# Closing batch-norm and layer-norm phase: the last graph's squared-deviation sum moved later, and the per-graph mean subtraction moved from the Vector engine to GpSimd with a deeper pipeline

A Trainium2 kernel in raw Bass, reviewed for correctness before it was run.

## The reference

~~~python
import numpy as np
import jax
import jax.numpy as jnp
def _softmax(x, axis=-1):
    return jax.nn.softmax(x, axis=axis)
def _gelu(x):
    return jax.nn.gelu(x, approximate=True)
def _silu(x):
    return jax.nn.silu(x)
def _sigmoid(x):
    return jax.nn.sigmoid(x)
def _layernorm(x, axis=-1, eps=1e-05):
    m = jnp.mean(x, axis=axis, keepdims=True)
    v = jnp.var(x, axis=axis, keepdims=True)
    return (x - m) / jnp.sqrt(v + eps)
def _scatter_add(tgt, idx, src, axis=0):
    return tgt.at[idx].add(src)
def _segment_sum(src, seg, n):
    return jax.ops.segment_sum(src, seg, n)
kernel_name = 'mk_adj_resnorm_d4_adj_r2_531361'
def setup_inputs(seed: int=0):
    np.random.seed(seed)
    _w = jnp.asarray
    def _rec_inputs():
        import jax
        import jax.numpy as jnp
        _gk = jax.random.key(seed)
        x = -0.000929 + 1 * jax.random.normal(jax.random.fold_in(_gk, 1), (8, 2048, 64), jnp.float32)
        _a = jax.random.bernoulli(jax.random.fold_in(_gk, 2), 0.000976562, (8, 2048, 2048))
        _a = jnp.logical_or(_a, jnp.eye(2048, dtype=bool))
        _af = _a.astype(jnp.float32)
        _af = _af * jax.random.uniform(jax.random.fold_in(_gk, 3), (8, 2048, 2048), jnp.float32, 0.05, 1)
        adj = _af
        _nm = jnp.ones((8, 2048), dtype=bool)
        nodemask = jnp.where(_nm, 1.0, 0.0).astype(jnp.float32)
        return (x, adj, nodemask)
    x, adj, nodemask = _rec_inputs()
    def _L0_gnn_setup():
        import jax, jax.numpy as jnp
        import numpy as np
        B, N, C, R = (4, 2048, 64, 16)
        EPS = 1e-12
        key = jax.random.key(seed)
        k_x, k_w, k_u = jax.random.split(key, 3)
        x = jax.random.normal(k_x, (B, N, C), dtype=jnp.float32)
        W = jax.random.uniform(k_w, (B, N, N), dtype=jnp.float32)
        U = 0.01 * jax.random.normal(k_u, (N, R), dtype=jnp.float32)
        w_scale = jnp.asarray(1.0, dtype=jnp.float32)
        return {'x': x, 'W': W, 'U': U, 'w_scale': w_scale}
    _L0_gnn_all = _L0_gnn_setup()
    _L0_gnn_in = {k: v for k, v in _L0_gnn_all.items() if k in ('U', 'w_scale')}
    del _L0_gnn_all
    def _L1_gnn_setup():
        import jax, jax.numpy as jnp
        import numpy as np
        NORM = 1.0
        def _glorot(key, shape):
            fan_in, fan_out = shape
            lim = float(np.sqrt(6.0 / (fan_in + fan_out)))
            return jax.random.uniform(key, shape, jnp.float32, -lim, lim)
        def _gcn_layer(h, adj, W, b):
            msg = h @ W + b
            agg = jnp.einsum('bij,bjd->bid', adj, msg) / NORM
            return jax.nn.relu(agg)
        key = jax.random.key(seed)
        ks = jax.random.split(key, 12)
        B, N = (8, 1024)
        latent, hidden, out_dim = (64, 128, 64)
        inp = {'latent_features': jax.random.normal(ks[0], (B, N, latent), jnp.float32), 'adjacency_matrix': jax.random.uniform(ks[1], (B, N, N), jnp.float32), 'node_mask': jnp.ones((B, N, 1), jnp.float32), 'W0': _glorot(ks[2], (latent, hidden)), 'b0': jnp.zeros((hidden,), jnp.float32), 'W1': _glorot(ks[3], (hidden, hidden)), 'b1': jnp.zeros((hidden,), jnp.float32), 'W2': _glorot(ks[4], (hidden, hidden)), 'b2': jnp.zeros((hidden,), jnp.float32), 'Wout': _glorot(ks[5], (hidden, out_dim)), 'bout': jnp.zeros((out_dim,), jnp.float32)}
        return inp
    _L1_gnn_all = _L1_gnn_setup()
    _L1_gnn_in = {k: v for k, v in _L1_gnn_all.items() if k in ('W0', 'b0', 'W1', 'b1', 'W2', 'b2', 'Wout', 'bout')}
    del _L1_gnn_all
    def _L2_gnn_setup():
        import jax, jax.numpy as jnp
        import numpy as np
        B, N, F_IN, F_OUT = (128, 256, 64, 64)
        key = jax.random.key(seed)
        k1, k2, k3, k4 = jax.random.split(key, 4)
        stdv = 1.0 / np.sqrt(F_OUT)
        inp = jax.random.normal(k1, (B, N, F_IN), dtype=jnp.float32)
        adj = jax.random.uniform(k2, (B, N, N), dtype=jnp.float32)
        weight = jax.random.uniform(k3, (F_IN, F_OUT), minval=-stdv, maxval=stdv, dtype=jnp.float32)
        bias = jax.random.uniform(k4, (F_OUT,), minval=-stdv, maxval=stdv, dtype=jnp.float32)
        return {'input': inp, 'adj': adj, 'weight': weight, 'bias': bias}
    _L2_gnn_all = _L2_gnn_setup()
    _L2_gnn_in = {k: v for k, v in _L2_gnn_all.items() if k in ('weight', 'bias')}
    del _L2_gnn_all
    def _L3_gnn_setup():
        import jax, jax.numpy as jnp
        import numpy as np
        B, N, D_IN, D_OUT = (16, 1024, 64, 64)
        BN_EPS = 1e-05
        key = jax.random.key(seed)
        k_x, k_adj, k_len, k_w = jax.random.split(key, 4)
        x = jax.random.normal(k_x, (B, N, D_IN), dtype=jnp.float32)
        adj_matrix = jax.random.uniform(k_adj, (B, N, N), dtype=jnp.float32)
        lengths = jax.random.randint(k_len, (B,), N // 2, N + 1)
        mask = (jnp.arange(N)[None, :] < lengths[:, None]).astype(jnp.float32)
        weight = jax.random.normal(k_w, (D_IN, D_OUT), dtype=jnp.float32) * np.sqrt(2.0 / (D_IN + D_OUT))
        bias = jnp.zeros((D_OUT,), dtype=jnp.float32)
        gamma = jnp.ones((D_OUT,), dtype=jnp.float32)
        beta = jnp.zeros((D_OUT,), dtype=jnp.float32)
        return {'x': x, 'adj_matrix': adj_matrix, 'mask': mask, 'weight': weight, 'bias': bias, 'gamma': gamma, 'beta': beta}
    _L3_gnn_all = _L3_gnn_setup()
    _L3_gnn_in = {k: v for k, v in _L3_gnn_all.items() if k in ('weight', 'bias', 'gamma', 'beta')}
    del _L3_gnn_all
    return {'x': x, 'adj': adj, 'nodemask': nodemask, 'L0_gnn_U': _L0_gnn_in['U'], 'L0_gnn_w_scale': _L0_gnn_in['w_scale'], 'L1_gnn_W0': _L1_gnn_in['W0'], 'L1_gnn_b0': _L1_gnn_in['b0'], 'L1_gnn_W1': _L1_gnn_in['W1'], 'L1_gnn_b1': _L1_gnn_in['b1'], 'L1_gnn_W2': _L1_gnn_in['W2'], 'L1_gnn_b2': _L1_gnn_in['b2'], 'L1_gnn_Wout': _L1_gnn_in['Wout'], 'L1_gnn_bout': _L1_gnn_in['bout'], 'L2_gnn_weight': _L2_gnn_in['weight'], 'L2_gnn_bias': _L2_gnn_in['bias'], 'L3_gnn_weight': _L3_gnn_in['weight'], 'L3_gnn_bias': _L3_gnn_in['bias'], 'L3_gnn_gamma': _L3_gnn_in['gamma'], 'L3_gnn_beta': _L3_gnn_in['beta']}
def reference(x, adj, nodemask, L0_gnn_U, L0_gnn_w_scale, L1_gnn_W0, L1_gnn_b0, L1_gnn_W1, L1_gnn_b1, L1_gnn_W2, L1_gnn_b2, L1_gnn_Wout, L1_gnn_bout, L2_gnn_weight, L2_gnn_bias, L3_gnn_weight, L3_gnn_bias, L3_gnn_gamma, L3_gnn_beta):
    import jax
    import jax.numpy as jnp
    def _L0_gnn_ref(x, W, U, w_scale):
        import jax, jax.numpy as jnp
        import numpy as np
        B, N, C, R = (4, 2048, 64, 16)
        EPS = 1e-12
        Ws = 0.5 * (W + jnp.swapaxes(W, -1, -2))
        A = jax.nn.sigmoid(U @ U.T)
        K = Ws * A[None, :, :]
        deg = jnp.maximum(K.sum(axis=-1), EPS)
        d = jax.lax.rsqrt(deg)
        K = K * d[:, :, None] * d[:, None, :]
        return w_scale * jnp.einsum('bnm,bmc->bnc', K, x)
    def _L1_gnn_ref(latent_features, adjacency_matrix, node_mask, W0, b0, W1, b1, W2, b2, Wout, bout):
        import jax, jax.numpy as jnp
        import numpy as np
        NORM = 1.0
        def _glorot(key, shape):
            fan_in, fan_out = shape
            lim = float(np.sqrt(6.0 / (fan_in + fan_out)))
            return jax.random.uniform(key, shape, jnp.float32, -lim, lim)
        def _gcn_layer(h, adj, W, b):
            msg = h @ W + b
            agg = jnp.einsum('bij,bjd->bid', adj, msg) / NORM
            return jax.nn.relu(agg)
        h = _gcn_layer(latent_features, adjacency_matrix, W0, b0)
        h = _gcn_layer(h, adjacency_matrix, W1, b1)
        h = _gcn_layer(h, adjacency_matrix, W2, b2)
        return (h @ Wout + bout) * node_mask
    def _L2_gnn_ref(input, adj, weight, bias):
        import jax, jax.numpy as jnp
        import numpy as np
        B, N, F_IN, F_OUT = (128, 256, 64, 64)
        support = jnp.einsum('bnf,fo->bno', input, weight)
        out = jnp.einsum('bmn,bmo->bno', adj, support)
        return out + bias
    def _L3_gnn_ref(x, adj_matrix, mask, weight, bias, gamma, beta):
        import jax, jax.numpy as jnp
        import numpy as np
        B, N, D_IN, D_OUT = (16, 1024, 64, 64)
        BN_EPS = 1e-05
        y = jnp.matmul(adj_matrix, x) + x
        y = jnp.matmul(y, weight) + bias
        norm = jnp.linalg.norm(y, axis=2, keepdims=True)
        y = y / jnp.maximum(norm, 1e-12)
        m = mask[..., None]
        cnt = jnp.sum(mask)
        mean = jnp.sum(y * m, axis=(0, 1)) / cnt
        var = jnp.sum((y - mean) ** 2 * m, axis=(0, 1)) / cnt
        y = ((y - mean) / jnp.sqrt(var + BN_EPS) * gamma + beta) * m
        return jax.nn.relu(y)
    x = _layernorm(x + _L0_gnn_ref(x, adj, L0_gnn_U, L0_gnn_w_scale), axis=-1)
    x = _layernorm(x + _L1_gnn_ref(x, adj, nodemask[..., None], L1_gnn_W0, L1_gnn_b0, L1_gnn_W1, L1_gnn_b1, L1_gnn_W2, L1_gnn_b2, L1_gnn_Wout, L1_gnn_bout), axis=-1)
    x = _layernorm(x + _L2_gnn_ref(x, adj, L2_gnn_weight, L2_gnn_bias), axis=-1)
    x = _layernorm(x + _L3_gnn_ref(x, adj, nodemask, L3_gnn_weight, L3_gnn_bias, L3_gnn_gamma, L3_gnn_beta), axis=-1)
    return x
_drawn_inputs = setup_inputs
def setup_inputs(seed=0):
    import zlib
    import numpy as np
    out = dict(_drawn_inputs(seed))
    spreads = {'L1_gnn_b0': (0.0, 0.1),
     'L1_gnn_b1': (0.0, 0.1),
     'L1_gnn_b2': (0.0, 0.1),
     'L1_gnn_bout': (0.0, 0.1),
     'L3_gnn_bias': (0.0, 0.711),
     'L3_gnn_gamma': (1.0, 0.2),
     'L3_gnn_beta': (0.0, 0.1)}
    factors = {'L0_gnn_U': 64.0}
    for name, (base, spread) in spreads.items():
        noise = np.random.default_rng([zlib.crc32(name.encode()), seed]).standard_normal(out[name].shape)
        drawn = base * np.exp(spread * noise) if base else spread * noise
        out[name] = jnp.asarray(drawn.astype(out[name].dtype))
    for name, factor in factors.items():
        out[name] = (out[name] * factor).astype(out[name].dtype)
    return out
~~~

## The kernel before

This version passed the check below.

Parts that the change does not touch are left out, as marked.

~~~python
import concourse.bass as bass
from concourse import mybir
from contextlib import ExitStack
F32 = mybir.dt.float32
F16 = mybir.dt.float16
BF16 = mybir.dt.bfloat16
ALU = mybir.AluOpType
ACT = mybir.ActivationFunctionType
AX = mybir.AxisListType
P = 128
B, N, C, H = 8, 2048, 64, 128
T = N // P
TP = T // 2
W = 512
HALF = T // 2
Q = N // W
TQ = W // P
R = 16
NC_ = T * C
LAYERS = 3
LN_EPS = 1e-5
DEG_EPS = 1e-12
BN_EPS = 1e-5
NORM_FLOOR = 1e-12
def build(nc, x_in, adj, mask_in, ut, wscale, w0, w1, w2, wout, l2w, l3w, b0, b1, b2, bout, l2b, l3b,
          gamma, beta, ident_in, fold_in, pick_in, out):
    ctx = ExitStack()
    with ctx:
        def sb(name, shape, dt=F32):
            return ctx.enter_context(nc.sbuf_tensor(name, shape, dt))
        def sem(name):
            return ctx.enter_context(nc.semaphore(name))
        def sems(name, n):
            return [sem(f"{name}{i}") for i in range(n)]
        y_all = nc.dram_tensor("y_all", (B, P, NC_), F32).ap()
        x3_all = nc.dram_tensor("x3_all", (B, P, NC_), F32).ap()
        at = sb("at", [P, 2, T, N], F16)
        pair = sb("pair", [P, 2, 2, N], F16)
        col_ring = sb("col_ring", [P, Q, TQ, P])
        row_ring = sb("row_ring", [P, Q, W])
        y = sb("y", [P, NC_])
        gate = sb("gate", [P, 2, W])
        rows = sb("rows", [P, 2, W])
        ht = sb("ht", [P, N])
        x = sb("x", [P, NC_])
        y_sum = sb("y_sum", [P, B * C])
        y_sqs = sb("y_sqs", [P, B * C])
# ... lines 48 to 81 left out
        acc = ctx.enter_context(nc.psum_tensor("acc", [P, Q, W], F32))
        side = ctx.enter_context(nc.psum_tensor("side", [P, 2, 2, W], F32))
# ... lines 84 to 98 left out
        k_done = sems("k_done", Q)
        k_summed = sem("k_summed")
        k_used = sems("k_used", Q)
        row_hi = sems("row_hi", Q)
        row_lo = sems("row_lo", Q)
        deg_sum = sem("deg_sum")
        deg_done = sem("deg_done")
        d_done = sem("d_done")
        v_done = sem("v_done")
        slot_used = sems("slot_used", 2)
        at_used = sem("at_used")
        prod = sem("prod")
        evac = sem("evac")
        proj = sem("proj")
        hid_mm = sem("hid_mm")
        msg_mm = sem("msg_mm")
        msg_f = sem("msg_f")
        msg_hi = sem("msg_hi")
        msg_lo = sem("msg_lo")
        agg = sem("agg")
        relu = sem("relu")
        wd_done = sem("wd_done")
        e_scaled = sem("e_scaled")
        y_masked = sem("y_masked")
        y_summed = sem("y_summed")
        y_shift = sem("y_shift")
        y_diff = sem("y_diff")
        y_diff2 = sem("y_diff2")
        y_diff2m = sem("y_diff2m")
        y_stats = sem("y_stats")
        e_sum = sem("e_sum")
        res_step = sem("res_step")
        res_done = sem("res_done")
        cent_sum = sem("cent_sum")
        cent_mean = sem("cent_mean")
        cent_x = sem("cent_x")
        e_sq = sem("e_sq")
        e_var = sem("e_var")
        e_veps = sem("e_veps")
        e_inverse = sem("e_inverse")
        e_newton = sem("e_newton")
        e_rstd = sem("e_rstd")
        e_x = sem("e_x")
        x_hi = sem("x_hi")
        x_lo = sem("x_lo")
        y_bias = sem("y_bias")
        y_sq = sem("y_sq")
        y_var = sem("y_var")
        y_floor = sem("y_floor")
        y_rstd = sem("y_rstd")
        y_done = sem("y_done")
        y_out = sem("y_out")
        x3_out = sem("x3_out")
        fy_in = sems("fy_in", B)
        fx_in = sems("fx_in", B)
        f_dve = sem("f_dve")
        sums_ready = sem("sums_ready")
        sums_mm = sem("sums_mm")
        var_inverse = sem("var_inverse")
        var_root = sem("var_root")
        shift_ready = sem("shift_ready")
        z_scaled = sem("z_scaled")
        z_shifted = sem("z_shifted")
        z_masked = sem("z_masked")
        z_step = sem("z_step")
        z_centred = sem("z_centred")
        z_sq = sem("z_sq")
        z_var = sem("z_var")
        z_inverse = sem("z_inverse")
        z_root = sem("z_root")
        z_newton = sem("z_newton")
        z_out = sem("z_out")
        f_out = sem("f_out")
        csum = part[:, 0, :]
        all_ones = w2s
        EPI = 3
        HC = HALF * C
        def half(ap, h):
            return ap[:, h * HC:(h + 1) * HC]
        def tiles(ap, h):
            return half(ap, h).rearrange("p (t c) -> p t c", c=C)
        def spread(ap, h):
            return ap[:, h * HALF:(h + 1) * HALF].unsqueeze(2).broadcast_to([P, HALF, C])
        def over_tiles(ap, n, w):
            return ap.unsqueeze(1).broadcast_to([P, n, w])
        def at_q(part_, i, q):
            return at[:, part_, bass.ds(i, 1), q * W:(q + 1) * W].rearrange("p a w -> p (a w)")
        def natural(e, h):
            bank = acc[:, h, :] if e == 3 else turn[:, h, :]
            return bank.rearrange("p (t c) -> p t c", c=C)
        def ring_block(s, q):
            return row_ring[:, q, :] if s == 0 else col_ring[:, q, :, :].rearrange("p t c -> p (t c)")
        PRODS = Q - 1 + Q
        N_CONSTS = 6 + 6 + 2 + 5 + 1 + 1
        W0_STEP = 10
        U_STEPS = W0_STEP + 3 * 4 + 3
        MEANS, INVERSE, ROOT, NEWTON = [9 * C + k * 2 * T for k in range(4)]
        OPEN = 1
        OPEN_K = 2
        def start_at_one(eng, *opened):
            for s in opened:
                eng.sem_inc(s, OPEN)
        block = ctx.enter_context(nc.Block())
        @block.sync
        def _(sp):
            def blocks(b, i, col_free, row_free):
                for q in range(Q):
                    for free, count in col_free:
                        sp.wait_ge(free[q], count)
                    sp.dma_start(col_ring[:, q, :, :],
                                 adj[bass.ds(b, 1), q * W:(q + 1) * W, bass.ds(i * P, P)]
                                 .rearrange("a (t p) c -> p (a t) c", p=P)).then_inc(col_in[q], 16)
                    for free, count in row_free:
                        sp.wait_ge(free[q], count)
                    sp.dma_start(row_ring[:, q, :], row_block(b, i, q)).then_inc(row_in[q], 16)
            def row_block(b, i, q):
                return adj[bass.ds(b, 1), bass.ds(i * P, P), q * W:(q + 1) * W].rearrange("a p c -> p (a c)")
            with sp.Fori(0, B) as b:
                last = [(row_lo, b * T + OPEN)]
                blocks(b, 0, last, last)
                sp.wait_ge(x3_out, (b + 1) * 16)
                sp.wait_ge(x_lo, b * 6 + OPEN)
                sp.dma_start(x[:, :], x_in[bass.ds(b, 1), :, :].rearrange("a p n -> p (a n)")).then_inc(x_in_done, 16)
                with sp.Fori(1, T) as i:
                    blocks(b, i, [(turned, b * T + i + OPEN)], [(row_used, b * T + i + OPEN)])
                for s in range(2):
                    for q in range(Q):
                        sp.wait_ge((row_used if s == 0 else turned)[q], (b + 1) * T + OPEN)
                        sp.dma_start(ring_block(s, q), row_block(b, s, q)).then_inc((row_in if s == 0 else col_in)[q], 16)
                with sp.Fori(1, TP) as jj:
                    for s in range(2):
                        for q in range(Q):
                            sp.wait_ge(row_lo[q], b * T + jj * 2 + s - 1 + OPEN)
                            sp.dma_start(ring_block(s, q), row_block(b, jj * 2 + s, q))\
                              .then_inc((row_in if s == 0 else col_in)[q], 16)
            yf = at[:, 0, 0:8, :].rearrange("p a n -> p (a n)").bitcast(F32)
            xf = at[:, 0, 8:16, :].rearrange("p a n -> p (a n)").bitcast(F32)
            sp.wait_ge(y_out, 16 * (B + 1))
            sp.wait_ge(x3_out, 16 * (B + 1))
            sp.wait_ge(at_used, B * T + T)
            for b in range(B):
                sp.dma_start(yf[:, b * NC_:(b + 1) * NC_], y_all[b]).then_inc(fy_in[b], 16)
            for b in range(B):
                sp.dma_start(xf[:, b * NC_:(b + 1) * NC_], x3_all[b]).then_inc(fx_in[b], 16)
            for b in range(B):
                sp.wait_ge(z_out, b + 1)
                sp.dma_start(out[b], xf[:, b * NC_:(b + 1) * NC_]).then_inc(f_out, 16)
            sp.wait_ge(f_out, 16 * B)
        @block.tensor
        def _(pe):
# ... lines 249 to 264 left out
            def project(e, weights, c):
                k = C if e == 0 else P
                for t in range(c * TQ, (c + 1) * TQ):
                    mm = nc.tensor.matmul(natural(e, t // HALF)[:, t % HALF, :], ht[0:k, t * P:(t + 1) * P],
                                          weights, start=True, stop=True)
                if c % 2:
# ... lines 271 to 275 left out
            def hidden(b, c):
                pe.wait_ge(evac, (b * 4 + 1) * Q + c + 1)
                nc.tensor.matmul(uu[:, c % 2, :], w0s[:, :], ht[:, c * W:(c + 1) * W], start=True, stop=True)\
                  .then_inc(hid_mm, 1)
            def messages(b, k, c):
# ... lines 281 to 284 left out
                for t in range(TQ):
                    a = (c * TQ + t) * P
                    mm = nc.tensor.matmul(turn[:, c % 2, t * H:(t + 1) * H], ht[:, a:a + P], (w1s, w2s)[k - 1][:, :],
                                          start=True, stop=True)
                mm.then_inc(msg_mm, 1)
# ... lines 290 to 458 left out
            pe.wait_ge(sums_ready, 1)
            nc.tensor.matmul(acc[:, 0, 0:C + 1], all_ones[:, :], ht[:, 0:C + 1], start=True, stop=True).then_inc(sums_mm, 1)
            pe.wait_ge(sums_ready, 2)
            nc.tensor.matmul(acc[:, 1, 0:C], all_ones[:, :], ht[:, 2 * C:3 * C], start=True, stop=True).then_inc(sums_mm, 1)
        @block.scalar
        def _(act):
# ... lines 465 to 503 left out
            def evacuate(b, e, c):
# ... lines 505 to 515 left out
                rows_ = slice(0, C if e == 0 else P)
                nc.scalar.activation(ht[rows_, c * W:(c + 1) * W], acc[rows_, c, :], ACT.Copy).then_inc(evac, 1)
            def rectify(b, k, c):
                if k == 0:
                    act.wait_ge(hid_mm, b * Q + c + 1)
                else:
                    act.wait_ge(agg, (b * LAYERS + k) * Q + c + 1)
                nc.scalar.activation(ht[:, c * W:(c + 1) * W], uu[:, c % 2, :] if k == 0 else acc[:, c, :],
                                     ACT.Relu).then_inc(relu, 1)
            def message_high(b, k, c):
# ... lines 526 to 610 left out
            for g in range(P // R):
                act.dma_start(ht[g * R:(g + 1) * R, :], ut).then_inc(u_in, 16)
            for dst, src in ((ident, ident_in), (fold, fold_in), (w1s, w1), (w2s, w2), (wouts, wout), (mask, mask_in)):
                act.dma_start(dst[:, :], src).then_inc(consts_in, 16)
# ... lines 615 to 638 left out
            stats(B - 1)
            xf = at[:, 0, 8:16, :].rearrange("p a n -> p (a n)").bitcast(F32)
            sqf = at[:, 1, 0:8, :].rearrange("p a n -> p (a n)").bitcast(F32)
            act.wait_ge(var_inverse, 1)
            nc.scalar.activation(ht[:, 4 * C:5 * C], ht[:, 3 * C:4 * C], ACT.Sqrt).then_inc(var_root, 1)
            def z_squares(b):
                act.wait_ge(z_centred, b + 1)
                nc.scalar.activation(sqf[:, b * NC_:(b + 1) * NC_], xf[:, b * NC_:(b + 1) * NC_], ACT.Square)\
                  .then_inc(z_sq, 1)
            z_squares(0)
            for b in range(B):
# ... lines 650 to 652 left out
                w = b % 2 * T
                nc.scalar.activation(ht[:, ROOT + w:ROOT + w + T], ht[:, INVERSE + w:INVERSE + w + T], ACT.Sqrt)\
                  .then_inc(z_root, 1)
        @block.vector
        def _(dve):
# ... lines 658 to 682 left out
            def mean_x(b):
# ... lines 684 to 686 left out
                dve.wait_ge(cent_sum, b + 1)
                nc.vector.tensor_scalar(mean[:, :], mean[:, :], -1.0 / C, None, ALU.mult).then_inc(cent_mean, 1)
                dve.wait_ge(cent_mean, b + 1)
            def norm(b, e, rows_between=False):
                nth = b * 2 * EPI + 2 * e + 1
                def scaled(h):
# ... lines 693 to 695 left out
                    elif e == 1:
                        m = mask[:, bass.ds(b * T + h * HALF, HALF)].unsqueeze(2).broadcast_to([P, HALF, C])
                        nc.vector.tensor_tensor(tiles(tmp, h), natural(e, h), m, ALU.mult).then_inc(e_scaled, 1)
                def summed(h):
# ... lines 700 to 767 left out
            def message(b, k, c):
                n = (b * 2 + k - 1) * Q + c
                dve.wait_ge(msg_mm, n + 1)
                nc.vector.tensor_tensor(rows[:, c % 2, :].rearrange("p (t h) -> p t h", h=H),
                                        turn[:, c % 2, :].rearrange("p (t h) -> p t h", h=H),
                                        over_tiles(bias[:, k - 1, :], TQ, H), ALU.add).then_inc(msg_f, 1)
                dve.wait_ge(msg_f, n + 1)
                dve.wait_ge(msg_hi, n + 1)
# ... lines 776 to 789 left out
            def y_sums(b):
                dve.wait_ge(y_masked, b + 1)
                sums = y_sum[:, bass.ds(b * C, C)]
                nc.vector.tensor_reduce(sums, sq.rearrange("p (t c) -> p c t", c=C), AX.X, ALU.add).then_inc(y_summed, 1)
                dve.wait_ge(y_summed, b + 1)
                nc.vector.scalar_tensor_tensor(y_mean, sums, -1.0, over[:, bass.ds(b, 1)].broadcast_to([P, C]),
                                               ALU.mult, ALU.mult).then_inc(y_shift, 1)
            def y_squares(b):
                sq_tiles = sq.rearrange("p (t c) -> p t c", c=C)
                dve.wait_ge(y_diff2, b + 1)
                nc.vector.tensor_tensor(sq_tiles, sq_tiles, mask[:, bass.ds(b * T, T)].unsqueeze(2).broadcast_to([P, T, C]),
                                        ALU.mult).then_inc(y_diff2m, 1)
                dve.wait_ge(y_diff2m, b + 1)
                nc.vector.tensor_reduce(y_sqs[:, bass.ds(b * C, C)], sq.rearrange("p (t c) -> p c t", c=C), AX.X, ALU.add)\
                  .then_inc(y_stats, 1)
            def layers_0_to_2(b, with_stats=False):
                with dve.Fori(2, TP) as jj:
# ... lines 807 to 822 left out
                if with_stats:
                    y_squares(b - 1)
                for q in range(Q):
                    row_low(b, 0, 0, q)
# ... lines 827 to 832 left out
            def layer_3(b, more):
                if more:
                    for s in range(2):
                        stripe(b + 1, 0, s, first=True, start=(s == 0))
                    mean_x(b + 1)
                for h in range(2):
                    dve.wait_ge(proj, b * 8 + 6 + h + 1)
                    if h == 0:
                        dve.wait_ge(y_out, (b + 1) * 16)
                    nc.vector.tensor_tensor(tiles(y, h), natural(3, h), over_tiles(cbias[:, 2, :], HALF, C),
                                            ALU.add).then_inc(y_bias, 1)
                if more:
                    stripe(b + 1, 1, 0)
                for h in range(2):
                    r = rstd[:, 0, h * HALF:(h + 1) * HALF]
                    dve.wait_ge(y_sq, b * 2 + h + 1)
                    nc.vector.tensor_reduce(r, tiles(tmp, h), AX.X, ALU.add).then_inc(y_var, 1)
                    dve.wait_ge(y_var, b * 2 + h + 1)
                    nc.vector.tensor_scalar(r, r, NORM_FLOOR ** 2, None, ALU.max).then_inc(y_floor, 1)
                if more:
                    stripe(b + 1, 1, 1)
                for h in range(2):
                    dve.wait_ge(y_rstd, b * 2 + h + 1)
                    nc.vector.tensor_tensor(tiles(y, h), tiles(y, h), spread(rstd[:, 1, :], h), ALU.mult)\
                      .then_inc(y_done, 1)
            start_at_one(dve, *row_used, *row_lo, *at_lo, k_done[1], k_done[3], x_lo, y_bias)
            u = [0]
            def u_next(ins):
                u[0] += 1
                ins.then_inc(u_step, 1)
                dve.wait_ge(u_step, u[0])
            u_next(nc.vector.memset(ones[:, :], 1.0))
            u_next(nc.vector.memset(half_neg[:, :], -0.5))
            dve.wait_ge(u_in, (1 + P // R) * 16)
            h1 = xs[:, :, :].rearrange("p t c -> p (t c)").bitcast(BF16)
            rounded = (h1, gate[:, :, :].rearrange("p a w -> p (a w)").bitcast(BF16))
            u_next(nc.vector.tensor_copy(h1, ht[:, :]))
            for lr in range(2):
                u_next(nc.vector.scalar_tensor_tensor(k_slot[:, lr, :], h1, pick[:, 2 * lr:2 * lr + 1], ht[:, :],
                                                      ALU.mult, ALU.add))
            for lr in range(2):
                u_next(nc.vector.tensor_copy(rounded[lr], k_slot[:, lr, :]))
            for lr, dst in ((0, ul), (1, ur)):
                u_next(nc.vector.scalar_tensor_tensor(dst[:, :], rounded[lr], pick[:, 2 * lr + 1:2 * lr + 2],
                                                      k_slot[:, lr, :], ALU.mult, ALU.add))
            dve.wait_ge(consts_in, N_CONSTS * 16)
            u_next(nc.vector.tensor_tensor(w0s[:, :], w0s[:, :], w0row, ALU.subtract))
            for w in (wouts[:, :], l2ws[:, :], cbias[:, 0, :], cbias[:, 1, :]):
                u_next(nc.vector.tensor_reduce(csum[:, 0:1], w, AX.X, ALU.add))
                u_next(nc.vector.tensor_scalar(csum[:, 1:2], csum[:, 0:1], -1.0 / C, None, ALU.mult))
                u_next(nc.vector.tensor_scalar(w, w, csum[:, 1:2], None, ALU.add))
            u_next(nc.vector.tensor_reduce(count[:, :], mask[:, :].rearrange("p (b t) -> p b t", t=T), AX.X, ALU.add))
            u_next(nc.vector.tensor_scalar(over[:, :], count[:, :], 1.0, None, ALU.max))
            u_next(nc.vector.reciprocal(over[:, :], over[:, :]))
            assert u[0] == U_STEPS
            mean_x(0)
            for jj in range(2):
                for s in range(2):
                    stripe(0, jj, s, first=(jj == 0), start=(jj + s == 0))
            layers_0_to_2(0)
            with dve.Fori(1, B) as b:
                layer_3(b - 1, True)
                layers_0_to_2(b, True)
            layer_3(B - 1, False)
            nc.vector.memset(all_ones[:, :], 1.0).then_inc(const_made, 1)
            y_sums(B - 1)
            y_squares(B - 1)
            yf = at[:, 0, 0:8, :].rearrange("p a n -> p (a n)").bitcast(F32)
            xf = at[:, 0, 8:16, :].rearrange("p a n -> p (a n)").bitcast(F32)
            sqf = at[:, 1, 0:8, :].rearrange("p a n -> p (a n)").bitcast(F32)
            work = at[:, 1, 8:10, :].rearrange("p a n -> p (a n)").bitcast(F32)
            step = [0]
            def link(ins):
                step[0] += 1
                ins.then_inc(f_dve, 1)
                dve.wait_ge(f_dve, step[0])
            def by_graph(ap):
                return ap.rearrange("p (b c) -> p b c", c=C)
            def over_channels(ap):
                return ap.unsqueeze(2).broadcast_to([P, B, C])
            means, rest, about, other = [work[:, k * B * C:(k + 1) * B * C] for k in range(4)]
            dve.wait_ge(y_stats, B)
            dve.wait_ge(at_used, B * T + T)
            link(nc.vector.tensor_reduce(ht[:, 0:C], y_sum[:, :].rearrange("p (b c) -> p c b", c=C), AX.X, ALU.add))
            nc.vector.tensor_reduce(ht[:, C:C + 1], count[:, :], AX.X, ALU.add).then_inc(sums_ready, 1)
            link(nc.vector.tensor_tensor(by_graph(means), by_graph(y_sum[:, :]), over_channels(over[:, :]), ALU.mult))
            link(nc.vector.tensor_tensor(by_graph(other), by_graph(means), over_channels(count[:, :]), ALU.mult))
            link(nc.vector.tensor_tensor(rest, y_sum[:, :], other, ALU.subtract))
            one_over, mu, var = ht[:, 8 * C:8 * C + 1], ht[:, 6 * C:7 * C], ht[:, 3 * C:4 * C]
            dve.wait_ge(sums_mm, 1)
            link(nc.vector.reciprocal(one_over, acc[:, 0, C:C + 1]))
            link(nc.vector.tensor_scalar(mu, acc[:, 0, 0:C], one_over, None, ALU.mult))
            link(nc.vector.tensor_tensor(by_graph(about), by_graph(means), over_tiles(mu, B, C), ALU.subtract))
            link(nc.vector.tensor_tensor(by_graph(other), by_graph(about), over_channels(count[:, :]), ALU.mult))
            link(nc.vector.scalar_tensor_tensor(other, rest, 2.0, other, ALU.mult, ALU.add))
            link(nc.vector.tensor_tensor(other, other, about, ALU.mult))
            link(nc.vector.tensor_tensor(other, other, y_sqs[:, :], ALU.add))
            nc.vector.tensor_reduce(ht[:, 2 * C:3 * C], other.rearrange("p (b c) -> p c b", c=C), AX.X, ALU.add)\
              .then_inc(sums_ready, 1)
            dve.wait_ge(sums_mm, 2)
            link(nc.vector.tensor_scalar(var, acc[:, 1, 0:C], one_over, BN_EPS, ALU.mult, ALU.add))
            nc.vector.reciprocal(var, var).then_inc(var_inverse, 1)
            root, newton = ht[:, 4 * C:5 * C], ht[:, 5 * C:6 * C]
            dve.wait_ge(var_root, 1)
            link(nc.vector.reciprocal(newton, root))
            link(nc.vector.tensor_tensor(newton, newton, var, ALU.mult))
            link(nc.vector.tensor_tensor(root, root, newton, ALU.add))
            scale, shift = ht[:, 4 * C:5 * C], ht[:, 7 * C:8 * C]
            link(nc.vector.scalar_tensor_tensor(scale, root, 0.5, cbias[:, 3, :], ALU.mult, ALU.mult))
            link(nc.vector.tensor_tensor(shift, mu, scale, ALU.mult))
            nc.vector.tensor_tensor(shift, cbias[:, 4, :], shift, ALU.subtract).then_inc(shift_ready, 1)
            def graph(ap, b):
                return ap[:, b * NC_:(b + 1) * NC_]
            def graph_tiles(ap, b):
                return graph(ap, b).rearrange("p (t c) -> p t c", c=C)
            def z_scale(b):
                dve.wait_ge(fy_in[b], 16)
                nc.vector.tensor_tensor(graph_tiles(yf, b), graph_tiles(yf, b), over_tiles(scale, T, C), ALU.mult)\
                  .then_inc(z_scaled, 1)
            def z_centre(b):
                m = ht[:, MEANS + b % 2 * T:MEANS + (b % 2 + 1) * T]
                dve.wait_ge(fx_in[b], 16)
                dve.wait_ge(z_masked, b + 1)
                nc.vector.scalar_tensor_tensor(graph(xf, b), graph(yf, b), 0.0, graph(xf, b), ALU.max, ALU.add)\
                  .then_inc(z_step, 1)
                dve.wait_ge(z_step, 3 * b + 1)
                nc.vector.tensor_reduce(m, graph_tiles(xf, b), AX.X, ALU.add).then_inc(z_step, 1)
                dve.wait_ge(z_step, 3 * b + 2)
                nc.vector.tensor_scalar(m, m, -1.0 / C, None, ALU.mult).then_inc(z_step, 1)
                dve.wait_ge(z_step, 3 * b + 3)
                nc.vector.tensor_tensor(graph_tiles(xf, b), graph_tiles(xf, b), m.unsqueeze(2).broadcast_to([P, T, C]),
                                        ALU.add).then_inc(z_centred, 1)
            def z_deviation(b):
                r = ht[:, INVERSE + b % 2 * T:INVERSE + (b % 2 + 1) * T]
                dve.wait_ge(z_sq, b + 1)
                nc.vector.tensor_reduce(r, graph_tiles(sqf, b), AX.X, ALU.add).then_inc(z_var, 1)
                dve.wait_ge(z_var, 2 * b + 1)
                nc.vector.tensor_scalar(r, r, 1.0 / C, LN_EPS, ALU.mult, ALU.add).then_inc(z_var, 1)
                dve.wait_ge(z_var, 2 * b + 2)
                nc.vector.reciprocal(r, r).then_inc(z_inverse, 1)
            def z_finish(b):
                w = b % 2 * T
                r, root, newton = [ht[:, k + w:k + w + T] for k in (INVERSE, ROOT, NEWTON)]
                dve.wait_ge(z_root, b + 1)
                nc.vector.reciprocal(newton, root).then_inc(z_newton, 1)
                dve.wait_ge(z_newton, 3 * b + 1)
                nc.vector.tensor_tensor(newton, newton, r, ALU.mult).then_inc(z_newton, 1)
                dve.wait_ge(z_newton, 3 * b + 2)
                nc.vector.tensor_tensor(root, root, newton, ALU.add).then_inc(z_newton, 1)
                dve.wait_ge(z_newton, 3 * b + 3)
                nc.vector.scalar_tensor_tensor(graph_tiles(xf, b), graph_tiles(xf, b), 0.5,
                                               root.unsqueeze(2).broadcast_to([P, T, C]), ALU.mult, ALU.mult)\
                  .then_inc(z_out, 1)
            z_scale(0)
            z_scale(1)
            for b in range(B):
                z_centre(b)
                if b + 2 < B:
                    z_scale(b + 2)
                if b >= 1:
                    z_finish(b - 1)
                z_deviation(b)
            z_finish(B - 1)
        @block.gpsimd
        def _(pool):
            def k_even(n, s, q):
                pool.wait_ge(row_used[q], n + 1 + OPEN)
                pool.wait_ge(gated[q], n + 1 + OPEN)
                k = k_slot[:, s, q * W:(q + 1) * W]
                nc.gpsimd.tensor_tensor(k, k, gate[:, 0, :], ALU.mult).then_inc(k_done[q], 1)
            start_at_one(pool, k_done[0], k_done[2])
            pool.wait_ge(u_step, 2)
            def scaled(b, jj, s):
                n = b * T + jj * 2 + s
                di = d[:, bass.ds(jj * 2 + s, 1)]
                pool.wait_ge(deg_done, n + 1)
                nc.gpsimd.tensor_tensor(di, deg[:, s, 1:2], half_neg[:, 0:1], ALU.pow).then_inc(d_done, 1)
                pool.wait_ge(d_done, n + 1)
                pool.wait_ge(x_in_done, (b + 1) * 16)
                pool.wait_ge(k_used[3], n - 1 + OPEN_K)
                nc.gpsimd.tensor_tensor(v[:, s, :], x[:, bass.ds((jj * 2 + s) * C, C)],
                                        di.broadcast_to([P, C]), ALU.mult).then_inc(v_done, 1)
            def stripe(b, jj, s, start=False):
                n = b * T + jj * 2 + s
                k_even(n, s, 0)
                if not start:
                    scaled(b, jj - 1 + s, 1 - s)
                k_even(n, s, 2)
            def residual(b, e):
                pool.wait_ge(x_lo, b * 6 + 2 * e + OPEN)
                all_x = x[:, :].rearrange("p (t c) -> p t c", c=C)
                bias_e = over_tiles(cbias[:, e - 1, :], T, C)
                if e == 1:
                    nc.gpsimd.tensor_tensor(sq_tiles, bias_e, spread_mask(b), ALU.mult).then_inc(res_step, 1)
                    pool.wait_ge(res_step, b + 1)
                    nc.gpsimd.tensor_tensor(x[:, :], x[:, :], sq, ALU.add).then_inc(res_done, 1)
                    pool.wait_ge(res_done, b * 2 + 1)
                else:
                    nc.gpsimd.tensor_tensor(all_x, all_x, bias_e, ALU.add).then_inc(res_done, 1)
            def spread_mask(b):
                return mask[:, bass.ds(b * T, T)].unsqueeze(2).broadcast_to([P, T, C])
            sq_tiles = sq.rearrange("p (t c) -> p t c", c=C)
            y_tiles = y[:, :].rearrange("p (t c) -> p t c", c=C)
            def stats(b):
                pool.wait_ge(y_done, b * 2 + 2)
                nc.gpsimd.tensor_tensor(sq_tiles, y_tiles, spread_mask(b), ALU.mult).then_inc(y_masked, 1)
                pool.wait_ge(y_shift, b + 1)
                nc.gpsimd.tensor_tensor(sq_tiles, y_tiles, over_tiles(y_mean, T, C), ALU.add).then_inc(y_diff, 1)
            def layers_0_to_2(b, with_stats=False):
                with pool.Fori(2, TP) as jj:
                    for s in range(2):
                        stripe(b, jj, s)
                scaled(b, TP - 1, 1)
                residual(b, 1)
                if with_stats:
                    stats(b - 1)
                residual(b, 2)
            def layer_3(b, more):
                if more:
                    for s in range(2):
                        stripe(b + 1, 0, s, start=(s == 0))
                    stripe(b + 1, 1, 0)
                for h in range(2):
                    r = slice(h * HALF, (h + 1) * HALF)
                    pool.wait_ge(y_floor, b * 2 + h + 1)
                    nc.gpsimd.tensor_tensor(rstd[:, 1, r], rstd[:, 0, r], half_neg[:, :], ALU.pow).then_inc(y_rstd, 1)
                if more:
                    stripe(b + 1, 1, 1)
            for jj in range(2):
                for s in range(2):
                    stripe(0, jj, s, start=(jj + s == 0))
            layers_0_to_2(0)
            with pool.Fori(1, B) as b:
                layer_3(b - 1, True)
                layers_0_to_2(b, True)
            layer_3(B - 1, False)
            stats(B - 1)
            yf = at[:, 0, 0:8, :].rearrange("p a n -> p (a n)").bitcast(F32)
            pool.wait_ge(shift_ready, 1)
            for b in range(B):
                z = yf[:, b * NC_:(b + 1) * NC_].rearrange("p (t c) -> p t c", c=C)
                pool.wait_ge(z_scaled, b + 1)
                nc.gpsimd.tensor_tensor(z, z, over_tiles(ht[:, 7 * C:8 * C], T, C), ALU.add).then_inc(z_shifted, 1)
                pool.wait_ge(z_shifted, b + 1)
                nc.gpsimd.tensor_tensor(z, z, spread_mask(b), ALU.mult).then_inc(z_masked, 1)
def kernel(x, adj, nodemask, L0_gnn_U, L0_gnn_w_scale, L1_gnn_W0, L1_gnn_b0, L1_gnn_W1, L1_gnn_b1, L1_gnn_W2,
           L1_gnn_b2, L1_gnn_Wout, L1_gnn_bout, L2_gnn_weight, L2_gnn_bias, L3_gnn_weight, L3_gnn_bias,
           L3_gnn_gamma, L3_gnn_beta):
    import numpy as np
    import concourse.bacc as bacc
    from concourse.bass_utils import run_bass_kernel_spmd
    products = [(0, 0), (0, 1), (1, 0), (1, 1), (0, 2), (2, 0), (1, 2), (2, 1)]
    pick = np.zeros((P, 4), np.float32)
    for g, sides in enumerate(products):
        for side, part in enumerate(sides):
            pick[g * R:(g + 1) * R, 2 * side] = -1.0 if part >= 1 else 0.0
            pick[g * R:(g + 1) * R, 2 * side + 1] = -1.0 if part >= 2 else 0.0
    eye = np.eye(P, dtype=np.float32)
    fold = np.eye(C, dtype=np.float32) - np.float32(1.0 / C)
    def a(v):
        return np.ascontiguousarray(np.asarray(v))
    arrays = {
        "x_in": a(np.asarray(x).reshape(B, T, P, C).transpose(0, 2, 1, 3)).reshape(B, P, NC_),
        "adj": a(adj),
        "mask_in": a(np.asarray(nodemask).reshape(B, T, P).transpose(2, 0, 1)).reshape(P, B * T),
        "ut": a(np.asarray(L0_gnn_U).T),
        "wscale": a(L0_gnn_w_scale).reshape(1),
        "w0": a(L1_gnn_W0), "w1": a(L1_gnn_W1), "w2": a(L1_gnn_W2), "wout": a(L1_gnn_Wout),
        "l2w": a(L2_gnn_weight), "l3w": a(L3_gnn_weight),
        "b0": a(L1_gnn_b0), "b1": a(L1_gnn_b1), "b2": a(L1_gnn_b2), "bout": a(L1_gnn_bout),
        "l2b": a(L2_gnn_bias), "l3b": a(L3_gnn_bias), "gamma": a(L3_gnn_gamma), "beta": a(L3_gnn_beta),
        "ident_in": eye, "fold_in": fold, "pick_in": pick,
    }
    nc = bacc.Bacc("TRN2", target_bir_lowering=False, num_devices=1)
    args = {n: nc.dram_tensor(n, v.shape, mybir.dt.from_np(v.dtype), kind="ExternalInput").ap()
            for n, v in arrays.items()}
    out = nc.dram_tensor("out", (B, P, NC_), F32, kind="ExternalOutput").ap()
    build(nc, *args.values(), out)
    r = run_bass_kernel_spmd(nc, [arrays], core_ids=[0])
    got = r.results[0]["out"]
    return got.reshape(B, P, T, C).transpose(0, 2, 1, 3).reshape(B, N, C)
~~~

## The change

The tail of the kernel is limited by the Vector engine, so the change takes work off it and hides its waits. `y_squares(B - 1)` now runs after the cross-graph mean arithmetic, so GpSimd and ScalarE can finish the last graph's deviations while the Vector engine computes `means`, `mu` and `about`. In the per-graph loop the Vector engine stops after the scaled mean and signals `z_mean`; GpSimd then adds that mean to `xf`. The variance and finishing steps each run one trip later, so the extra engine hop is covered by other graphs' work.

~~~diff
--- before.py
+++ after.py
@@ -160,8 +160,9 @@
         z_scaled = sem("z_scaled")
         z_shifted = sem("z_shifted")
         z_masked = sem("z_masked")
         z_step = sem("z_step")
+        z_mean = sem("z_mean")
         z_centred = sem("z_centred")
         z_sq = sem("z_sq")
         z_var = sem("z_var")
         z_inverse = sem("z_inverse")
@@ -895,9 +896,8 @@
                 layers_0_to_2(b, True)
             layer_3(B - 1, False)
             nc.vector.memset(all_ones[:, :], 1.0).then_inc(const_made, 1)
             y_sums(B - 1)
-            y_squares(B - 1)
             yf = at[:, 0, 0:8, :].rearrange("p a n -> p (a n)").bitcast(F32)
             xf = at[:, 0, 8:16, :].rearrange("p a n -> p (a n)").bitcast(F32)
             sqf = at[:, 1, 0:8, :].rearrange("p a n -> p (a n)").bitcast(F32)
             work = at[:, 1, 8:10, :].rearrange("p a n -> p (a n)").bitcast(F32)
@@ -910,9 +910,9 @@
                 return ap.rearrange("p (b c) -> p b c", c=C)
             def over_channels(ap):
                 return ap.unsqueeze(2).broadcast_to([P, B, C])
             means, rest, about, other = [work[:, k * B * C:(k + 1) * B * C] for k in range(4)]
-            dve.wait_ge(y_stats, B)
+            dve.wait_ge(y_summed, B)
             dve.wait_ge(at_used, B * T + T)
             link(nc.vector.tensor_reduce(ht[:, 0:C], y_sum[:, :].rearrange("p (b c) -> p c b", c=C), AX.X, ALU.add))
             nc.vector.tensor_reduce(ht[:, C:C + 1], count[:, :], AX.X, ALU.add).then_inc(sums_ready, 1)
             link(nc.vector.tensor_tensor(by_graph(means), by_graph(y_sum[:, :]), over_channels(over[:, :]), ALU.mult))
@@ -925,8 +925,10 @@
             link(nc.vector.tensor_tensor(by_graph(about), by_graph(means), over_tiles(mu, B, C), ALU.subtract))
             link(nc.vector.tensor_tensor(by_graph(other), by_graph(about), over_channels(count[:, :]), ALU.mult))
             link(nc.vector.scalar_tensor_tensor(other, rest, 2.0, other, ALU.mult, ALU.add))
             link(nc.vector.tensor_tensor(other, other, about, ALU.mult))
+            y_squares(B - 1)
+            dve.wait_ge(y_stats, B)
             link(nc.vector.tensor_tensor(other, other, y_sqs[:, :], ALU.add))
             nc.vector.tensor_reduce(ht[:, 2 * C:3 * C], other.rearrange("p (b c) -> p c b", c=C), AX.X, ALU.add)\
               .then_inc(sums_ready, 1)
             dve.wait_ge(sums_mm, 2)
@@ -948,21 +950,18 @@
             def z_scale(b):
                 dve.wait_ge(fy_in[b], 16)
                 nc.vector.tensor_tensor(graph_tiles(yf, b), graph_tiles(yf, b), over_tiles(scale, T, C), ALU.mult)\
                   .then_inc(z_scaled, 1)
-            def z_centre(b):
+            def z_residual(b):
                 m = ht[:, MEANS + b % 2 * T:MEANS + (b % 2 + 1) * T]
                 dve.wait_ge(fx_in[b], 16)
                 dve.wait_ge(z_masked, b + 1)
                 nc.vector.scalar_tensor_tensor(graph(xf, b), graph(yf, b), 0.0, graph(xf, b), ALU.max, ALU.add)\
                   .then_inc(z_step, 1)
-                dve.wait_ge(z_step, 3 * b + 1)
+                dve.wait_ge(z_step, 2 * b + 1)
                 nc.vector.tensor_reduce(m, graph_tiles(xf, b), AX.X, ALU.add).then_inc(z_step, 1)
-                dve.wait_ge(z_step, 3 * b + 2)
-                nc.vector.tensor_scalar(m, m, -1.0 / C, None, ALU.mult).then_inc(z_step, 1)
-                dve.wait_ge(z_step, 3 * b + 3)
-                nc.vector.tensor_tensor(graph_tiles(xf, b), graph_tiles(xf, b), m.unsqueeze(2).broadcast_to([P, T, C]),
-                                        ALU.add).then_inc(z_centred, 1)
+                dve.wait_ge(z_step, 2 * b + 2)
+                nc.vector.tensor_scalar(m, m, -1.0 / C, None, ALU.mult).then_inc(z_mean, 1)
             def z_deviation(b):
                 r = ht[:, INVERSE + b % 2 * T:INVERSE + (b % 2 + 1) * T]
                 dve.wait_ge(z_sq, b + 1)
                 nc.vector.tensor_reduce(r, graph_tiles(sqf, b), AX.X, ALU.add).then_inc(z_var, 1)
@@ -984,16 +983,17 @@
                                                root.unsqueeze(2).broadcast_to([P, T, C]), ALU.mult, ALU.mult)\
                   .then_inc(z_out, 1)
             z_scale(0)
             z_scale(1)
-            for b in range(B):
-                z_centre(b)
+            for b in range(B + 2):
+                if b < B:
+                    z_residual(b)
                 if b + 2 < B:
                     z_scale(b + 2)
-                if b >= 1:
-                    z_finish(b - 1)
-                z_deviation(b)
-            z_finish(B - 1)
+                if 1 <= b <= B:
+                    z_deviation(b - 1)
+                if b >= 2:
+                    z_finish(b - 2)
         @block.gpsimd
         def _(pool):
             def k_even(n, s, q):
                 pool.wait_ge(row_used[q], n + 1 + OPEN)
@@ -1067,15 +1067,22 @@
                 layers_0_to_2(b, True)
             layer_3(B - 1, False)
             stats(B - 1)
             yf = at[:, 0, 0:8, :].rearrange("p a n -> p (a n)").bitcast(F32)
+            xf = at[:, 0, 8:16, :].rearrange("p a n -> p (a n)").bitcast(F32)
             pool.wait_ge(shift_ready, 1)
-            for b in range(B):
-                z = yf[:, b * NC_:(b + 1) * NC_].rearrange("p (t c) -> p t c", c=C)
-                pool.wait_ge(z_scaled, b + 1)
-                nc.gpsimd.tensor_tensor(z, z, over_tiles(ht[:, 7 * C:8 * C], T, C), ALU.add).then_inc(z_shifted, 1)
-                pool.wait_ge(z_shifted, b + 1)
-                nc.gpsimd.tensor_tensor(z, z, spread_mask(b), ALU.mult).then_inc(z_masked, 1)
+            for b in range(B + 1):
+                if b < B:
+                    z = yf[:, b * NC_:(b + 1) * NC_].rearrange("p (t c) -> p t c", c=C)
+                    pool.wait_ge(z_scaled, b + 1)
+                    nc.gpsimd.tensor_tensor(z, z, over_tiles(ht[:, 7 * C:8 * C], T, C), ALU.add).then_inc(z_shifted, 1)
+                    pool.wait_ge(z_shifted, b + 1)
+                    nc.gpsimd.tensor_tensor(z, z, spread_mask(b), ALU.mult).then_inc(z_masked, 1)
+                if b >= 1:
+                    r = xf[:, (b - 1) * NC_:b * NC_].rearrange("p (t c) -> p t c", c=C)
+                    m = ht[:, MEANS + (b - 1) % 2 * T:MEANS + ((b - 1) % 2 + 1) * T]
+                    pool.wait_ge(z_mean, b)
+                    nc.gpsimd.tensor_tensor(r, r, m.unsqueeze(2).broadcast_to([P, T, C]), ALU.add).then_inc(z_centred, 1)
 def kernel(x, adj, nodemask, L0_gnn_U, L0_gnn_w_scale, L1_gnn_W0, L1_gnn_b0, L1_gnn_W1, L1_gnn_b1, L1_gnn_W2,
            L1_gnn_b2, L1_gnn_Wout, L1_gnn_bout, L2_gnn_weight, L2_gnn_bias, L3_gnn_weight, L3_gnn_bias,
            L3_gnn_gamma, L3_gnn_beta):
     import numpy as np
~~~

## The check

The check is the build for the chip, then a run in the instruction-level simulator with its race detector on. The run must end, and the outputs must be finite and agree with the reference within bounds. The ways it can end:

A. it passes
B. a data race: two accesses to the same memory (SBUF, PSUM or DRAM) that nothing orders, a PSUM bank conflict among them
C. a semaphore race: a wait that different increments can meet, or an increment or clear that is not ordered with a wait and can change what the wait sees
D. deadlock or hang: instructions wait on each other for ever, whether the build finds the cycle, the simulator stops, or the run times out
E. NaN or inf turns up in an output or on the way
F. wrong values: finite, but they differ from the reference by more than the check allows
G. a read of memory that was never written or still holds another tile's data, or an access out of bounds
H. the build refuses the kernel: no space, an operand or instruction that the hardware rules do not allow, or a check of the builder such as low-precision accumulation
I. the chip stops the program with an error

## The review, before the run

**Deadlock over the new order.** Vector trip b issues residual(b), scale(b+2), deviation(b-1), finish(b-2). GpSimd trip b issues shift(b), mask(b), centre(b-1).
- residual(b) needs `z_masked` b+1. GpSimd reaches mask(b) after centre(b-2), which needs only residual(b-2), and after `z_scaled` b+1, which comes from trip b-2 or the two scales before the loop.
- deviation(b-1) needs `z_sq` b, hence `z_centred` b, hence `z_mean` b. That comes from residual(b-1), one trip earlier.
- finish(b-2) needs `z_root` b-1. Part of the ScalarE loop is not shown. If it squares graph b-1 before taking root b-2, that square needs centre(b-1), already required by deviation(b-1).
- At the tail, GpSimd trip 8 does only centre(7). Vector trip 8 does deviation(7) and finish(6), and trip 9 does finish(7). Every graph gets each step once, and the chain never points forward.

**Counts.** `z_step` now rises by 2 per graph, and its waits are `2 * b + 1` and `2 * b + 2`. `z_mean` rises once per graph, and GpSimd waits for b before centring graph b-1. `z_centred` now has GpSimd as its only incrementer, still 8 in all. `z_var` (2 per graph), `z_newton` (3 per graph), `z_inverse` and `z_out` still rise in graph order.

**`MEANS` slots (two, reused every second graph).** This place deserves the least trust, because the reader is now another engine. residual(b) overwrites the slot centre(b-2) read. deviation(b-2) ran on the Vector engine in trip b-1. It waits for `z_sq` b-1, whose Square waited for `z_centred` b-1, which centre(b-2) increments. The overwrite is therefore ordered by semaphores. `z_masked` b+1 also lies behind centre(b-2) in the GpSimd stream.

**`INVERSE`, `ROOT`, `NEWTON`.** deviation(b) runs in trip b+1 and finish(b-2) in trip b, so the old inverse is consumed first. ScalarE's read of it is closed by the `z_root` wait. ScalarE rewrites `ROOT` after `z_inverse` b+1, which follows finish(b-2) in the Vector stream. The old code relied on that same in-order argument. Columns are 576–607, 608–639, 640–671 and 672–703, clear of `shift` (448–511) and `one_over` (512).

**`xf`.** The DMA load is waited for by `fx_in[b]`. The residual write and the reduce's read are both waited for through `z_step` before the `z_mean` increment. GpSimd rewrites the tile. ScalarE reads it after `z_centred`. finish(b) follows `z_root`, and the output DMA follows `z_out`. Every link is explicit. GpSimd's centring touches a different graph from the instructions next to it, and mask still waits for `z_shifted`.

**Moved `y_squares`.** `sums` and `means` need `y_sum` but not `y_sqs`; the new `dve.wait_ge(y_summed, B)` covers `y_sum` with exactly 8 increments. `y_sqs` is first read after `dve.wait_ge(y_stats, B)`. In the meantime the Vector engine writes `ht` and `at[:, 1, 8:10]` while GpSimd and ScalarE use `y`, `y_mean` and `sq`. The declarations of `sq` and `y_mean` are not shown. In the steady loop they are live during layer 1, when all of `ht` and `at` is in use, so overlap there is very unlikely. Nothing between `y_sums` and `y_squares` on the Vector engine waits for GpSimd or ScalarE, and neither of those needs the moved work first.

**PSUM.** The sums go to `acc` banks 0 and 1. PE waits on `sums_ready`, and Vector reads wait on `sums_mm`. The last earlier readers of those banks precede in the Vector stream. Nothing here changed.

**Legality.** GpSimd touches only SBUF, as the Trainium skill's PSUM page requires. The broadcast operand has the same form as `spread_mask(b)`. All operands start at partition 0, so the two-quadrant hazard on the skill's VectorE page does not arise. One more semaphore brings the visible list to about 100, against the 256 on the core, of which some are reserved; the hidden declarations are unlikely to fill the rest.

**Numerics.** The operations and their per-element order are unchanged; only the engine doing one fp32 add differs.

Chances: A 93%, B 3%, C 1%, D 1%, E 0.3%, F 0.7%, G 0.4%, H 0.5%, I 0.1%.

Forecast: A

## The result

The version passed the check.

## Which parts matter

Each of these was run through the same check:

- the change without its part at lines 914 to 929 (from `dve.wait_ge(y_stats, B)`) of the kernel before: deadlocked ("DeadlockException: Deadlock detected! / simulate(): machine quiescent with 25 timeline(s) still parked — deadlock: /   core 0 I-310: parked on SemWait { wait: SyncWait { sync_type: semaphore, id: 237, ant_name: Some("z_out"), wait_mode: sem_ge_imm, wait_value: Some(1), wait_reg: None }, receive_overhead_ns: 0 }")
- the change without its part at lines 958 to 964 (from `dve.wait_ge(z_step, 3 * b + 1)`) of the kernel before: deadlocked ("DeadlockException: Deadlock detected! / simulate(): machine quiescent with 41 timeline(s) still parked — deadlock: /   core 0 I-310: parked on SemWait { wait: SyncWait { sync_type: semaphore, id: 237, ant_name: Some("z_out"), wait_mode: sem_ge_imm, wait_value: Some(1), wait_reg: None }, receive_overhead_ns: 0 }")

## Why

**The moved `y_squares(B - 1)`.** The new first wait, `dve.wait_ge(y_summed, B)`, is already met when reached: `y_sums(B - 1)` contains `dve.wait_ge(y_summed, b + 1)` with b = 7. The arithmetic from `means` to `about` reads `y_sum`, `count` and `over`, never `y_sqs`. The first reader of `y_sqs` is `link(nc.vector.tensor_tensor(other, other, y_sqs[:, :], ALU.add))`, directly behind the new `y_squares(B - 1)` and `dve.wait_ge(y_stats, B)`.

The count is exact. The loop `dve.Fori(1, B)` calls `y_squares(b - 1)` seven times, and the moved call gives the eighth `y_stats`.

The first run with a part left out fits this. The old call was deleted, the new one was absent, and the old `dve.wait_ge(y_stats, B)` stood at the top. Seven increments then met a wait for eight. By reading, the Vector engine stops there, before `shift_ready` and the first `z_out`. The tool reports a deadlock with the SyncEngine's `z_out` wait for 1 parked.

**The mean's handover.** The chain for one graph has four links:
- the residual write and the reduce are closed by `z_step` at `2 * b + 1` and `2 * b + 2`;
- the scaled mean increments `z_mean`;
- GpSimd's `pool.wait_ge(z_mean, b)` precedes centring graph b-1;
- its `z_centred` releases the Square.

The second run with a part left out shows that the producer must move with the consumer. The Vector engine keeps the old body, with three `z_step` per graph and its own `z_centred`, so nothing increments `z_mean`.

In code order, GpSimd trip 1 does shift(1) and mask(1), then waits for `z_mean` 1 for ever. Vector trip 2 begins with `z_residual(2)`, which needs `z_masked` 3. That would come from GpSimd trip 2, behind the stuck wait. `z_finish(0)` stands later in Vector trip 2, so the first `z_out` never comes. The parked `z_out` wait fits this; the message shows no other parked wait.

**Why the complete version makes progress.** Vector trip b needs from GpSimd mask(b) and centre(b-1). Both lie in GpSimd trip b, which needs `z_scaled` b+1, given in Vector trip b-2 or before the loop, and `z_mean` b from Vector trip b-1.

**Two-slot columns of `ht`.** z_residual(b) rewrites the mean that centre(b-2) read. That read is closed by `z_centred` b-1, then the Square, then `z_sq` b-1, which deviation(b-2) waited for in Vector trip b-1.

deviation(b) rewrites `INVERSE` in trip b+1, one trip after finish(b-2) consumed the old value. With deviation ahead of finish in each trip, depth two is the limit: delaying finish by one more trip would let deviation(b-1) overwrite the inverse that finish(b-3) still needs. That slip was not run.

**Numerics.** The mean subtraction is the same fp32 add on another engine.

**Not settled.** Part of ScalarE's loop and the declarations of `sq` and `y_mean` are left out. For them the clean run with the race detector is the evidence. A version with `y_squares` moved but without the new `y_stats` wait was not run.

## On a chip

The pass does not show that the move saves time: the Trainium skill's SBUF page says a Vector instruction with two SBUF inputs contends with a GpSimd instruction that reads SBUF, and the later one to issue blocks. No run on a chip is shown, so the overlap there is open.

## The review in hindsight

The forecast was right. The deciding step was writing out one trip of each engine ("Vector trip b issues residual(b), scale(b+2), deviation(b-1), finish(b-2). GpSimd trip b issues shift(b), mask(b), centre(b-1)") and showing that each wait is met by the same or an earlier trip. The second run with a part left out broke a link this walk names, `z_mean` from the previous trip; the first, by reading, stopped ahead of the loop, in the batch-norm sums, which the walk does not cover.

The `MEANS` argument was also sound, since it followed the overwrite back through `z_sq` and `z_centred` instead of relying on engine order alone.

One small gap: the review counted `y_summed` to 8 but only said that `y_sqs` is read after `dve.wait_ge(y_stats, B)`. It did not count `y_stats` as seven from `dve.Fori(1, B)` plus one from the moved call. That count is what the first of those runs broke.

## What to carry to other kernels

When a step is moved down a stream or to another engine, check that its call, its increment and its wait moved together, and count the increments against the final wait; both runs with half of a move missing deadlocked. In such a hang the parked wait that the tool prints may lie far downstream: here both runs named `z_out`, while by reading the missing increments were `y_stats` and `z_mean`. When a pipeline over two-slot buffers gets deeper, write one trip of each engine side by side and check what orders the last reader of a slot before its next writer.
